# A change to a kernel

A Trainium2 kernel in raw Bass. Each change is traced through the code before it is run; then its result is given, and at the end why.

## The inputs

From the reference program:

~~~python
kernel_name = 'mk_adaln_attn_ffn_d1_seqx_r8_5a3939'
~~~

The reference program's inputs, by name, type and shape:

~~~text
x: float32 [32, 32, 512]
itok_B_0_30: int32 [32]
itok_B_0_7: int32 [32]
L0_cond_weights: float32 [32, 32, 32]
L0_attn_wq: float32 [512, 512]
L0_attn_wk: float32 [512, 512]
L0_attn_wv: float32 [512, 512]
L0_attn_wo: float32 [512, 512]
L0_cond2_W: float32 [512, 512]
L0_cond2_Wr: float32 [8, 512]
L0_cond2_A: float32 [8, 16, 512]
L0_cond2_B: float32 [8, 512, 16]
L0_ffn_up: float32 [16, 32, 128]
L0_ffn_down: float32 [16, 128, 32]
L0_ffn_perm: int32 [512]
~~~

## The kernel

This version passes the check below. Parts that the changes do not touch are left out, as marked.

~~~python
from contextlib import ExitStack
import numpy as np
import concourse.bass as bass
from concourse import mybir
F32 = mybir.dt.float32
F32R = mybir.dt.float32r
I32 = mybir.dt.int32
U32 = mybir.dt.uint32
BF16 = mybir.dt.bfloat16
ALU = mybir.AluOpType
ACT = mybir.ActivationFunctionType
AX_X = mybir.AxisListType.X
P = 128
B, T, D = 32, 32, 512
NH, HD = 32, 16
E, R = 8, 16
FH, FD, FM = 16, 32, 128
LANG_BIAS, SCALING = 5.0, 2.0
KC = D // P
TILES = B * T // P
BT = P // T
GT = 2
G = TILES // GT
N = GT * P
HC = P // HD
HG = HC // 2
XS = 2
MASKED = -1.0e30
NEVER = -3.0e38
_AT = {}
_W = 0
for _name, _n in [("ident", P), ("cos", T), ("sin", T), ("causal", T), ("head", HG), ("seq", BT),
                  ("pos", 1), ("expert", E), ("expert16", E)]:
    _AT[_name] = (_W, _W + _n)
    _W += _n
CW = _W
def constants():
    p = np.arange(P)
    c = np.zeros((P, CW), np.float32)
    def put(name, v):
        c[:, _AT[name][0]:_AT[name][1]] = v
# ... lines 42 to 46 left out
    put("cos", np.cos(by_row))
    put("sin", np.where((p % HD < HD // 2)[:, None], -np.sin(by_row), np.sin(by_row)))
    put("causal", np.where(np.arange(T)[None] <= (p % T)[:, None], 0.0, MASKED))
    put("head", (p // HD % HG)[:, None] == np.arange(HG)[None])
    put("seq", (p // T)[:, None] == np.arange(BT)[None])
    put("pos", (p % T)[:, None])
    put("expert", np.arange(E)[None])
    put("expert16", np.arange(E)[None] + 16)
    return c
def build(nc, x, xT, who, wcond, wq, wk, wv, wo, w2b, wr, wa, up, down, perm, consts, cols, rows, out):
    ctx = ExitStack()
    with ctx:
        def sb(name, shape, dt=F32):
            return ctx.enter_context(nc.sbuf_tensor(name, shape, dt))
        def sem(name):
            return ctx.enter_context(nc.semaphore(name))
        WT = {n: sb(f"{n}T", [P, 2, KC, D], F32R) for n in ("wq", "wk", "wv", "wo", "w2")}
# ... lines 64 to 70 left out
        xs = sb("xs", [P, XS, GT, D])
        wg = sb("wg", [P, TILES, T])
        wbd = sb("wbd", [P, GT, BT, T])
        xc = sb("xc", [P, 2, KC, N], F32R)
        qr = sb("qr", [P, KC, N])
        kr = sb("kr", [P, KC, N])
        rot = sb("rot", [P, 2, N])
        kbd = sb("kbd", [P, GT, KC, BT, HG * T])
        vz = sb("vz", [P, 3, NH // 2, 3 * HD])
        pr = sb("pr", [P, 5, NH // 2, T])
        pbd = sb("pbd", [P, 2, NH // 2, BT, T])
        x1 = sb("x1", [P, 2, KC, N], F32R)
        xt = sb("xt", [P, 2, KC, N])
# ... lines 84 to 92 left out
        def rows_of(tile):
            return tile.rearrange("p (c k) -> p c k", c=KC)
# ... lines 95 to 99 left out
        WB = D + P
# ... lines 101 to 108 left out
        def rot_of(g, i):
            return rot_odd if g == 0 and i % 2 else rot[:, :, :]
        def ropes_to(g, i):
            return 4 * g + i if g else min(i + 1, 3)
        kbd_pbd = [kbd[:, i, :, :, :].rearrange("p c b k -> p (c b k)").rearrange("p (h b t) -> p h b t", b=BT, t=T)
                   for i in range(2)]
        def pbd_of(g, t, i):
            return kbd_pbd[i] if (g, t) == (G - 1, 1) else pbd[:, i, :, :, :]
        def pT(i):
            return pr[:, (i - 1) % 5, :, :]
# ... lines 119 to 124 left out
        def cut(*shape):
            n = int(np.prod(shape))
            v = small[:, _s[0]:_s[0] + n]
            _s[0] += n
            return v if len(shape) == 1 else v.rearrange("p (a b) -> p a b", a=shape[0])
        mx, sm = cut(4, NH // 2), cut(4, NH // 2)
        langf = cut(TILES)
# ... lines 132 to 137 left out
        ids = sb("ids", [P, 3, TILES], I32)
        def con(name):
            return cst[:, _AT[name][0]:_AT[name][1]]
        ident = con("ident")
        BANKS = {"A": 2, "S": 2, "F": 4}
        rings = {r: [ctx.enter_context(nc.psum_tensor(f"ps_{r}{i}", [P, 512], F32)) for i in range(n)]
# ... lines 144 to 146 left out
        def A(g, k):
            return "A", 8 * g + k
        def S_at(g):
            return 8 * g - 2 if g else 0
        def S_scores(g, i):
            return "S", S_at(g) + i
        def PVi(g, t):
            return "S", S_at(g) + 4 + (2 if g else 1) * t
        def S_down(g, h):
            return "S", S_at(g + 1) + (5 + 2 * h if g + 1 < G else h)
        F_AT = {}
        def f_fill(*names):
            for name in names:
                F_AT[name] = len(F_AT)
        f_fill(("w2", 0), ("w2", 1), ("w2", 2), ("b", 0), ("w2", 3))
        def f_ffn(g):
            f_fill((g, "LR"), (g, "LH"), (g, "W", 0), (g, "LT"), (g, "W", 1), (g, "GTR"))
            f_fill(*((g, "UP", r, j) for r in range(2) for j in range(4)))
# ... lines 165 to 170 left out
        def Fi(*name):
            return "F", F_AT[name]
        def vz_of(g, t):
            return vz[:, (GT * g + t) % 3, :, :]
        def prep(name, k=0):
            return Fi(name, k)
        def wait_rope(eng, g, i):
            if (g, i) == (0, 3):
                eng.wait_ge(roped_v, 1)
            else:
                eng.wait_ge(roped, ropes_to(g, i))
        def wait_kbd(eng, g, t, c):
            s = (kbd_v, kbd_p)[c % 2] if g else (kbd_p, kbd_v)[c // 2]
            eng.wait_ge(s, 4 * g + 2 * t + (c // 2 if g else c % 2) + 1)
        COND, Q, K_, V = 0, 2, 4, 6
        def bank(item):
            r, n = item
            return rings[r][n % BANKS[r]]
        def wait_free(eng, item):
            r, n = item
            if n >= BANKS[r]:
                eng.wait_ge(free[r][n % BANKS[r]], n // BANKS[r])
        def wait_full(eng, item):
            r, n = item
            eng.wait_ge(full[r][n % BANKS[r]], n // BANKS[r] + 1)
        def wait_read(eng, item):
            r, n = item
            eng.wait_ge(free[r][n % BANKS[r]], n // BANKS[r] + 1)
        W_AT = {"wq": 0, "wk": 2, "wv": 4, "wo": 6, "a": 8, "r": 9}
        def wait_w(eng, name, n=2):
            if name == "wo":
                eng.wait_ge(wo_lo, n)
            else:
                eng.wait_ge(w_lo, W_AT[name] + n - (2 if name in ("a", "r") else 0))
        def wait_scored(eng, n):
            tile, c = n // KC, n % KC
            if c == KC - 1:
                wait_full(eng, S_scores(tile // GT, 2 * (tile % GT) + 1))
            else:
                eng.wait_ge(scored, (KC - 1) * tile + c + 1)
        def wait_pv(eng, n):
            tile, c = n // 4, n % 4
            if c == 3:
                wait_full(eng, PVi(tile // GT, tile % GT))
            else:
                eng.wait_ge(pv_done, 3 * tile + c + 1)
        def s_full(item):
            return full[item[0]][item[1] % BANKS[item[0]]]
        def s_free(item):
            return free[item[0]][item[1] % BANKS[item[0]]]
        d_x = [sem(f"d_x{g}") for g in range(G)]
        d_cst, d_ids, d_permc = sem("d_cst"), sem("d_ids"), sem("d_permc")
        d_w = {n: sem(f"d_{n}") for n in ("wq", "wk", "wv", "wo", "w2b", "a", "r")}
        d_seq, d_rows = sem("d_seq"), sem("d_rows")
        d_wq2 = sem("d_wq2")
        d_xt = [sem(f"d_xt{g}") for g in range(G)]
        d_x1 = [sem(f"d_x1_{g}") for g in range(G)]
        d_up, d_dn, d_wg, d_wgs = sem("d_up"), sem("d_dn"), sem("d_wg"), sem("d_wgs")
        w_hi, w_lo, wo_lo = sem("w_hi"), sem("w_lo"), sem("wo_lo")
        d_out = [sem(f"d_out{g}") for g in range(G)]
        idx_ready = sem("idx_ready")
        setup = sem("setup")
        wbd_ready = sem("wbd_ready")
        vz_zero = sem("vz_zero")
        prep_hi = sem("prep_hi")
        rows_ready = sem("rows_ready")
        d_cols, unperm_ready, y_hi = sem("d_cols"), sem("unperm_ready"), sem("y_hi")
        xc_hi = sem("xc_hi")
        rot_shuf, rot_sin, roped = sem("rot_shuf"), sem("rot_sin"), sem("roped")
        rot_v, roped_v = sem("rot_v"), sem("roped_v")
        kbd_v, kbd_p, scored = sem("kbd_v"), sem("kbd_p"), sem("scored")
        maxed, exped = sem("maxed"), sem("exped")
        mask_ready = sem("mask_ready")
        summed, recip, normed, turned = sem("summed"), sem("recip"), sem("normed"), sem("turned")
        pbd_zero, pbd_a, pv_done = sem("pbd_zero"), sem("pbd_a"), sem("pv_done")
        pbd_v, kbd_zero = sem("pbd_v"), sem("kbd_zero")
        o_hi = sem("o_hi")
        x1_hi, x1_low = sem("x1_hi"), sem("x1_low")
        gstep, gex_ready = sem("gstep"), sem("gex_ready")
        gap, gexp = sem("gap"), sem("gexp")
        hg_hi, hg_ready = sem("hg_hi"), sem("hg_ready")
        x_d = x.rearrange("(g t b) c d -> g (b c) t d", g=G, t=GT)
        out_d = out.rearrange("(g c p) n -> g p c n", g=G, p=P)
        w_d = {"wq": wq, "wk": wk, "wv": wv, "wo": wo}
        block = ctx.enter_context(nc.Block())
        @block.sync
        def _(sp):
            def load_x(g):
                sp.dma_start(xs[:, g % XS, :, :], x_d[g]).then_inc(d_x[g], 16)
            def load_xt(g):
                sp.dma_start(xt[:, g % 2, :, :], xT[g]).then_inc(d_xt[g], 16)
            def load_w(name):
                sp.dma_start(raw[name], w_d[name].rearrange("(c p) k -> p c k", p=P)).then_inc(d_w[name], 16)
            sp.dma_start(cst[:, :], consts).then_inc(d_cst, 16)
            wq_rows = wq.rearrange("(c p) k -> p c k", p=P)
            sp.dma_start(raw["wq"][:, 0:2, :], wq_rows[:, 0:2, :]).then_inc(d_w["wq"], 16)
            load_x(0)
            sp.dma_start(raw["wq"][:, 2:4, :], wq_rows[:, 2:4, :]).then_inc(d_wq2, 16)
            sp.wait_ge(d_wg, 16 * GT)
            load_w("wk")
            load_w("wv")
            sp.wait_ge(d_seq, 16)
            sp.dma_start(rows, seq_rows).then_inc(d_rows, 16)
            load_x(1)
            sp.wait_ge(d_rows, 16)
            sp.dma_start(wg[:, GT:TILES, :],
                         rows.rearrange("(t b) (c d) -> (b c) t d", b=BT, c=T)[:, GT:TILES, :]).then_inc(d_wgs, 16)
            wait_w(sp, "wk")
            load_w("wo")
            sp.dma_start(raw_a, wa.rearrange("(c p) k -> p c k", p=P)).then_inc(d_w["a"], 16)
            sp.dma_start(upw[:, :, :], up).then_inc(d_up, 16)
            sp.dma_start(dn[:, :, :], down).then_inc(d_dn, 16)
            wait_full(sp, A(0, COND + 1))
            load_x(2)
            load_xt(0)
            wait_w(sp, "wv")
            with nc.allow_non_contiguous_dma(reason="the router's eight columns, once"):
                sp.dma_start(raw_r, wr.rearrange("(c p) k -> p c k", p=P)).then_inc(d_w["r"], 16)
            wait_full(sp, prep("w2", KC - 1))
            load_xt(1)
            wait_full(sp, A(1, COND + 1))
            load_x(3)
            wait_full(sp, A(2, COND + 1))
            sp.dma_start(col_no, cols).then_inc(d_cols, 16)
            for g in range(G - 1):
                for i in range(2):
                    wait_read(sp, Fi(g, "WO", i))
                sp.dma_start(out_d[g], xt[:, g % 2, :, :]).then_inc(d_x1[g], 16)
                if g + 2 < G:
                    sp.wait_ge(d_x1[g], 16)
                    sp.wait_ge(x1_low, 2 * g + 2)
                    load_xt(g + 2)
            for i in range(2):
                at = slice(2 * i, 2 * i + 2)
                wait_read(sp, Fi(G - 1, "UN", i))
                sp.dma_start(out_d[G - 1][:, at, :], xt[:, (G - 1) % 2, at, :]).then_inc(d_out[G - 1], 16)
            for g in range(G):
                sp.wait_ge(d_out[g], 16 * KC if g < G - 1 else 16 * 2)
        @block.gpsimd
        def _(pool):
            pool.memset(vz[:, :, :, :], 0.0).then_inc(vz_zero, 1)
            def cond_rows(t):
                pool.indirect_dma_start(out=wg[:, t, :], out_offset=None,
                                        in_=wcond.rearrange("s c d -> (s c) d"),
                                        in_offset=bass.IndirectOffsetOnAxis(ap=idx[:, t:t + 1], axis=0)
                                        ).then_inc(d_wg, 16)
            def cond_seqs():
                pool.indirect_dma_start(out=seq_rows, out_offset=None,
                                        in_=wcond.rearrange("s c d -> s (c d)"),
                                        in_offset=bass.IndirectOffsetOnAxis(
                                            ap=ids[0:B, 2, 0:1].bitcast(U32), axis=0)
                                        ).then_inc(d_seq, 16)
            def perm_rows():
                for c in range(KC):
                    pool.indirect_dma_start(out=raw_w2b[c], out_offset=None, in_=w2b,
                                            in_offset=bass.IndirectOffsetOnAxis(
                                                ap=permc[:, c:c + 1].bitcast(U32), axis=0)
                                            ).then_inc(d_w["w2b"], 16)
            def rope(g, i):
                dst = (qr, kr)[i // 2][:, 2 * (i % 2):2 * (i % 2) + 2, :].rearrange("p c (b d) -> p (c b) d", d=T)
                rv = rot_of(g, i).rearrange("p c (b d) -> p (c b) d", d=T)
                pool.wait_ge(rot_shuf, ropes_to(g, i))
                pool.tensor_tensor(rv, rv, con("sin").unsqueeze(1).to_broadcast([P, 2 * N // T, T]),
                                   ALU.mult).then_inc(rot_sin, 1)
                pool.wait_ge(rot_sin, ropes_to(g, i))
                wait_read(pool, A(g, (Q, K_)[i // 2] + i % 2))
                pool.tensor_tensor(dst, dst, rv, ALU.add).then_inc(roped, 1)
            def k_blocks(g, t, c):
                n = 8 * g + 4 * t + c
                wait_rope(pool, g, 2 + c // 2)
                if g == 0 and t == 1:
                    wait_full(pool, prep("w2", KC - 1))
                if g:
                    wait_scored(pool, n - GT * KC)
                kv = kr[:, c, P * t:P * t + P].rearrange("p (b s) -> p b s", b=BT)
                pool.tensor_tensor(
                    kbd[:, t, c, :, :].rearrange("p b (h s) -> p b h s", h=HG),
                    kv.unsqueeze(2).to_broadcast([P, BT, HG, T]),
                    con("head").unsqueeze(1).unsqueeze(3).to_broadcast([P, BT, HG, T]),
                    ALU.mult).then_inc(kbd_p, 1)
            def kbd_zeros(t):
                wait_full(pool, S_scores(G - 1, 2 * t + 1))
                pool.memset(kbd[:, t, :, :, :], 0.0).then_inc(kbd_zero, 1)
            def wo_los():
                for h in range(2):
                    rows = slice(2 * h, 2 * h + 2)
                    pool.wait_ge(w_hi, W_AT["wo"] + h + 1)
                    pool.tensor_tensor(WT["wo"][:, 1, rows, :], raw["wo"][:, rows, :],
                                       WT["wo"][:, 0, rows, :].bitcast(F32), ALU.subtract).then_inc(wo_lo, 1)
            def add_rows(g):
                pool.wait_ge(rows_ready, G - 1)
                pool.wait_ge(d_x1[g], 16)
                for c in range(KC):
                    wait_read(pool, S_down(g, c // 2))
                    pool.indirect_dma_start(out=out, out_offset=bass.IndirectOffsetOnAxis(
                                                ap=row_at[:, g, c:c + 1], axis=0),
                                            in_=y[:, c, :], in_offset=None, compute_op=ALU.add
                                            ).then_inc(d_out[g], 16)
            def norm(g, i):
                n = 4 * g + i
                pool.wait_ge(recip, n + 1)
                pool.tensor_tensor(pr[:, i, :, :], pr[:, i, :, :],
                                   mx[:, i, :].unsqueeze(2).to_broadcast([P, NH // 2, T]),
                                   ALU.mult).then_inc(normed, 1)
            pool.wait_ge(idx_ready, 1)
            cond_rows(0)
            cond_rows(1)
            pool.wait_ge(d_ids, 16)
            cond_seqs()
            pool.memset(pbd[:, 1, :, :, :], 0.0).then_inc(pbd_zero, 1)
            pool.wait_ge(d_permc, 16)
            pool.wait_ge(d_w["wk"], 16)
            perm_rows()
            for i in range(3):
                rope(0, i)
            for t in range(GT):
                for c in range(2):
                    k_blocks(0, t, c)
            wait_w(pool, "wq")
            pool.memset(pbd[:, 0, :, :, :], 0.0).then_inc(pbd_zero, 1)
            for g in range(G):
                if g == G - 1:
                    kbd_zeros(0)
                norm(g, 0)
                norm(g, 1)
                if g == G - 1:
                    kbd_zeros(1)
                if g == 0:
                    wo_los()
                if g + 1 < G:
                    rope(g + 1, 0)
                norm(g, 2)
                norm(g, 3)
                if g + 1 < G:
                    for i in range(1, 4):
                        rope(g + 1, i)
                    for t in range(GT):
                        k_blocks(g + 1, t, 1)
                        k_blocks(g + 1, t, 3)
                if g:
                    add_rows(g - 1)
        @block.tensor
        def _(pe):
            def mm3(dst, hi_l, lo_l, hi_r, lo_r, start, stop, skip=False):
                pe.matmul(dst, hi_l, hi_r, start=start, stop=False, skip_group_check=skip)
                pe.matmul(dst, hi_l, lo_r, start=False, stop=False, skip_group_check=skip)
                return pe.matmul(dst, lo_l, hi_r, start=False, stop=stop, skip_group_check=skip)
            def prep_w2(k):
                it = prep("w2", k)
                wait_free(pe, it)
                for c in range(KC):
                    last = pe.transpose(bank(it)[:, P * c:P * c + P], raw_w2b[c][:, P * k:P * k + P], ident)
                last.then_inc(s_full(it), 1)
            def prep_b():
                it = prep("b")
                wait_free(pe, it)
                for c in range(KC):
                    last = pe.transpose(bank(it)[:, P * c:P * c + P], raw_w2b[c][:, D:WB], ident)
                last.then_inc(s_full(it), 1)
            def cond(g, t):
                pe.wait_ge(d_x[g], 16)
                pe.wait_ge(wbd_ready, g + 1)
                it = A(g, COND + t)
                wait_free(pe, it)
                for c in range(KC):
                    last = pe.matmul(bank(it)[:, P * c:P * c + P], xs[:, g % XS, t, P * c:P * c + P],
                                     wbd[:, t, :, :], start=True, stop=True)
                last.then_inc(s_full(it), 1)
            def qk(g, name, first, i):
                W = WT[name]
                if name == "wq" and i == 0:
                    for t in range(GT):
                        wait_read(pe, A(g, COND + t))
                it = A(g, first + i)
                wait_free(pe, it)
                for h in range(2):
                    c = 2 * i + h
                    for k in range(KC):
                        if g == 0 and c == 0 and k % 2 == 0:
                            wait_w(pe, name, k // 2 + 1)
                        last = mm3(bank(it)[:, N * h:N * h + N],
                                   W[:, 0, k, P * c:P * c + P], W[:, 1, k, P * c:P * c + P],
                                   xc[:, 0, k, :], xc[:, 1, k, :], k == 0, k == KC - 1)
                last.then_inc(s_full(it), 1)
            def v(g, t):
                it = A(g, V + t)
                wait_free(pe, it)
                W = WT["wv"]
                for k in range(KC):
                    last = mm3(bank(it)[:, :], xc[:, 0, k, P * t:P * t + P], xc[:, 1, k, P * t:P * t + P],
                               W[:, 0, k, :], W[:, 1, k, :], k == 0, k == KC - 1)
                last.then_inc(s_full(it), 1)
            def scores(g, t):
                its = [S_scores(g, 2 * t + r) for r in range(2)]
                if g == 0 and t == 0:
                    pe.wait_ge(mask_ready, 2)
                for it in its:
                    wait_free(pe, it)
                    pe.matmul(bank(it)[:, :], ident_b[:, :], mask_b[:, :].unsqueeze(1).to_broadcast([P, NH // 2, T]),
                              start=True, stop=False, skip_group_check=True)
                wait_rope(pe, g, 3)
                for c in range(KC):
                    wait_kbd(pe, g, t, c)
                    for b in range(BT):
                        at = P * t + T * b
                        for r in range(2):
                            rows = slice(P // 2 * r, P // 2 * r + P // 2)
                            last = pe.matmul(bank(its[r])[T * b:T * b + T, P * c:P * c + P],
                                             qr[rows, c, at:at + T], kbd[rows, t, c, b, :], start=False, stop=True,
                                             skip_group_check=True)
                            if c == KC - 1 and b == BT - 1:
                                last.then_inc(s_full(its[r]), 1)
                    if c < KC - 1:
                        last.then_inc(scored, 1)
            def pv(g, t, c):
# ... lines 486 to 493 left out
                for e in range(2):
                    for j in range(4):
                        last = pe.matmul(bank(it)[32 * j:32 * j + 32, P * c:P * c + P],
                                         vz_of(g, t)[:, 4 * c + j, HD * e:HD * e + 2 * HD],
                                         pbd_of(g, t, c // 2)[:, HC * (c % 2) + 2 * j + e, :, :],
                                         start=(e == 0), stop=(e == 1), skip_group_check=True)
                last.then_inc(pv_done if c < KC - 1 else s_full(it), 1)
            def wo_proj(g, i):
                it = Fi(g, "WO", i)
# ... lines 503 to 513 left out
            def lora_down(g):
                lr, lh = Fi(g, "LR"), Fi(g, "LH")
                wait_free(pe, lr)
                wait_free(pe, lh)
                for i in range(2):
                    pe.wait_ge(x1_low, 2 * g + i + 1)
                    for it, m, w in ((lr, E, rT), (lh, P, aT)):
                        for k in (2 * i, 2 * i + 1):
                            last = mm3(bank(it)[0:m, 0:N], w[:, 0, k, :], w[:, 1, k, :],
                                       x1[:, 0, k, :], x1[:, 1, k, :], k == 0, k == KC - 1)
                        if i == 1:
                            last.then_inc(s_full(it), 1)
            def turn_logits(g):
                it = Fi(g, "LT")
                wait_free(pe, it)
                wait_read(pe, Fi(g, "LR"))
                for t in range(GT):
                    last = pe.transpose(bank(it)[:, E * t:E * t + E], lg[:, P * t:P * t + P], ident[0:E, 0:E])
                last.then_inc(s_full(it), 1)
            def turn_gates(g):
                it = Fi(g, "GTR")
                wait_free(pe, it)
                pe.wait_ge(gex_ready, g + 1)
                for t in range(GT):
                    last = pe.transpose(bank(it)[:, P * t:P * t + P],
                                        gex[:, t, :, :].rearrange("p e r -> p (e r)"), ident)
                last.then_inc(s_full(it), 1)
            def experts_base(g, c):
                it = Fi(g, "W", c // 2)
                if c % 2 == 0:
                    wait_free(pe, it)
                W, h = WT["w2"], c % 2
                for k in range(KC):
                    mm3(bank(it)[:, N * h:N * h + N], W[:, 0, k, P * c:P * c + P], W[:, 1, k, P * c:P * c + P],
                        x1[:, 0, k, :], x1[:, 1, k, :], h == 0 and k == 0, False, skip=True)
            def experts_lora(g, i):
                it = Fi(g, "W", i)
                pe.wait_ge(hg_ready, g + 1)
                for h in range(2):
                    c = 2 * i + h
                    last = mm3(bank(it)[:, N * h:N * h + N], bT[:, 0, P * c:P * c + P], bT[:, 1, P * c:P * c + P],
                               hg[:, 0, :], hg[:, 1, :], False, h == 1, skip=True)
                last.then_inc(s_full(it), 1)
            def ffn_up(g, r):
                wait_read(pe, Fi(g, "W", r))
                for c in (2 * r, 2 * r + 1):
                    for j in range(4):
                        it = Fi(g, "UP", r, j)
                        if c % 2 == 0:
                            wait_free(pe, it)
                        at = slice(FD * j, FD * j + FD)
                        last = pe.matmul(bank(it)[:, N * (c % 2):N * (c % 2) + N], upw[at, c, :], x2[at, c, :],
                                         start=True, stop=True)
                        if c % 2:
                            last.then_inc(s_full(it), 1)
            def ffn_down(g, c):
                it = S_down(g, c // 2)
                if c % 2 == 0:
                    wait_free(pe, it)
                    for j in range(4):
                        wait_read(pe, Fi(g, "UP", c // 2, j))
                for j in range(4):
                    last = pe.matmul(bank(it)[32 * j:32 * j + 32, N * (c % 2):N * (c % 2) + N],
                                     dn[:, 4 * c + j, :], act[:, c // 2, j, c % 2, :],
                                     start=True, stop=True)
                if c % 2:
                    last.then_inc(s_full(it), 1)
# ... lines 581 to 612 left out
            for g in range(G):
# ... lines 614 to 627 left out
                if more:
                    qk(g + 1, "wq", Q, 1)
                else:
                    for c in range(KC):
                        pv(g, 0, c)
# ... lines 633 to 649 left out
                elif more:
# ... lines 651 to 667 left out
                    pv(g, 1, 3)
                else:
                    ffn_up(g - 1, 0)
                    ffn_up(g - 1, 1)
# ... lines 672 to 684 left out
                if g == 0:
                    wait_read(pe, prep("w2", KC - 1))
                    wait_read(pe, prep("b"))
                    wait_w(pe, "r", 1)
                    pe.wait_ge(d_up, 16)
                    pe.wait_ge(d_dn, 16)
            lora_down(G - 1)
            experts_base(G - 1, 0)
# ... lines 693 to 709 left out
        def _(sc):
            def copy(dst, src):
                return sc.activation(dst, src, ACT.Copy)
            def w_his(name, src, dst, landed):
                for h, got in enumerate(landed):
                    if got is not None:
                        sc.wait_ge(got, 16)
                    rows = slice(KC // len(landed) * h, KC // len(landed) * h + KC // len(landed))
                    copy(dst[:, 0, rows, :], src[:, rows, :]).then_inc(w_hi, 1)
            def blocks(g):
                sc.wait_ge(d_wgs, 16)
                wait_full(sc, A(g - 1, COND + 1))
                for b in range(BT):
                    i = sc.activation(wbd[:, :, b, :], wg[:, GT * g:GT * g + GT, :], ACT.Copy,
                                      scale=con("seq")[:, b:b + 1])
                i.then_inc(wbd_ready, 1)
            def turned_hi(it, dst):
                wait_full(sc, it)
                copy(dst, bank(it)[:, :]).then_inc(prep_hi, 1)
            def cond_hi(g, t):
                it = A(g, COND + t)
                wait_full(sc, it)
                copy(xc[:, 0, :, P * t:P * t + P], bank(it)[:, :].rearrange("p (c n) -> p c n", c=KC)
                     ).then_inc(xc_hi, 1)
            def v_out(g, t):
                it = A(g, V + t)
                if g == 0 and t == 0:
                    sc.wait_ge(vz_zero, 1)
                if GT * g + t >= 3:
                    wait_full(sc, PVi(*divmod(GT * g + t - 3, GT)))
                wait_full(sc, it)
                dst = vz_of(g, t).rearrange("p q (s f) -> p q s f", f=HD)[:, :, 0:3:2, :]
                copy(dst, bank(it)[:, :].rearrange("p (q s f) -> p q s f", s=2, f=HD)).then_inc(s_free(it), 1)
            def exp(g, i):
                wait_read(sc, S_scores(g, i))
                sc.activation(pr[:, i, :, :], pr[:, i, :, :], ACT.Exp, scale=float(HD) ** -0.5
                              ).then_inc(exped, 1)
            def gate_exp(g):
                sc.wait_ge(gap, g + 1)
                sc.activation(e2, e2, ACT.Exp).then_inc(gexp, 1)
            def gelu_table(g):
                sc.activation(unused[:, g:g + 1], con("pos"), ACT.Gelu)
            def h_out(g):
                it = Fi(g, "LH")
                wait_full(sc, it)
                copy(hs, bank(it)[:, 0:N]).then_inc(s_free(it), 1)
            def probs_block(g, t, i):
# ... lines 757 to 760 left out
                elif n >= 2:
                    wait_pv(sc, 2 * (n - 2) + 1)
                else:
                    sc.wait_ge(pbd_zero, 2)
                for b in range(BT if g < G - 1 else 2):
                    at = slice(T * b, T * b + T)
                    last = copy(pbd_of(g, t, i)[at, :, b, :], pT(2 * t + i)[at, :, :])
                last.then_inc(pbd_a, 1)
            def split_hi(it, dst, s):
                wait_full(sc, it)
                copy(dst, bank(it)[:, :].rearrange("p (c n) -> p c n", n=dst.shape[-1])).then_inc(s, 1)
            def gelu(g, r):
                for j in range(4):
                    it = Fi(g, "UP", r, j)
                    wait_full(sc, it)
                    if g and j == 0:
                        wait_full(sc, S_down(g - 1, r))
                    sc.activation(act[:, r, j, :, :], bank(it)[:, :].rearrange("p (h n) -> p h n", h=2), ACT.Gelu
                                  ).then_inc(s_free(it), 1)
            def x2_out(g):
                for i in range(2):
                    it = Fi(g, "W", i)
                    wait_full(sc, it)
                    copy(x2[:, 2 * i:2 * i + 2, :], bank(it)[:, :].rearrange("p (c n) -> p c n", n=N)
                         ).then_inc(s_free(it), 1)
            def y_out(g, i):
                it = S_down(g, i)
                wait_full(sc, it)
                if g:
                    sc.wait_ge(d_out[g - 1], 16 * KC)
                copy(y[:, 2 * i:2 * i + 2, :], bank(it)[:, :].rearrange("p (c n) -> p c n", n=N)
                     ).then_inc(s_free(it), 1)
            def y_his(i):
                wait_full(sc, Fi(G - 1, "WO", 1))
                split_hi(S_down(G - 1, i), y2[:, 0, 2 * i:2 * i + 2, :], y_hi)
            def o_out(g, t):
                if g + 1 < G:
                    wait_full(sc, A(g + 1, V + t))
                split_hi(PVi(g, t), attn[:, 0, :, P * t:P * t + P], o_hi)
            def x1_out(g, i):
                wait_read(sc, Fi(g, "WO", i))
                copy(x1[:, 0, 2 * i:2 * i + 2, :], xt[:, g % 2, 2 * i:2 * i + 2, :]).then_inc(x1_hi, 1)
# ... lines 803 to 806 left out
            cond_hi(0, 1)
            w_his("wk", raw["wk"], WT["wk"], (d_w["wk"], None))
            w_his("wv", raw["wv"], WT["wv"], (d_w["wv"], None))
            blocks(1)
            for k in range(KC - 1):
                turned_hi(prep("w2", k), WT["w2"][:, 0, k, :])
            turned_hi(prep("b"), bT[:, 0, :])
            w_his("wo", raw["wo"], WT["wo"], (d_w["wo"], None))
            v_out(0, 0)
            turned_hi(prep("w2", KC - 1), WT["w2"][:, 0, KC - 1, :])
# ... lines 817 to 823 left out
            for g in range(G):
# ... lines 825 to 840 left out
                if not more:
# ... lines 842 to 847 left out
                    y_out(g - 1, 1)
                else:
                    if g:
                        probs_block(g, 0, 0)
                        gelu(g - 1, 0)
                        probs_block(g, 0, 1)
                        gelu(g - 1, 1)
                    probs_block(g, 1, 0)
                    v_out(g + 1, 0)
                    o_out(g, 0)
                    if g:
                        y_out(g - 1, 0)
                    probs_block(g, 1, 1)
                    v_out(g + 1, 1)
                    if g:
                        y_out(g - 1, 1)
                    o_out(g, 1)
                x1_out(g, 0)
                if g + 2 < G:
                    wait_full(sc, Fi(g, "WO", 1))
                    cond_hi(g + 2, 0)
                x1_out(g, 1)
                if g + 2 < G:
                    cond_hi(g + 2, 1)
            h_out(G - 1)
            gate_exp(G - 1)
            gelu_table(G - 1)
            x2_out(G - 1)
            gelu(G - 1, 0)
            gelu(G - 1, 1)
            y_his(0)
            y_his(1)
        @block.vector
        def _(ve):
            steps = [0]
            def step(ins):
                steps[0] += 1
                ins.then_inc(setup, 1)
                ve.wait_ge(setup, steps[0])
            def split_lo(it, hi, lo, s_hi, n_hi):
                ve.wait_ge(s_hi, n_hi)
                src = bank(it)[:, 0:hi.free_size()]
                if len(hi.shape) == 3:
                    src = src.rearrange("p (c n) -> p c n", n=hi.shape[-1])
                wait_full(ve, it)
                ve.tensor_tensor(lo, src, hi.bitcast(F32), ALU.subtract).then_inc(s_free(it), 1)
            def w_los(name, src, dst, n, halves=(0, 1)):
                for h in halves[:n]:
                    rows = slice(KC // n * h, KC // n * h + KC // n)
                    ve.wait_ge(w_hi, W_AT[name] + h + 1)
                    ve.tensor_tensor(dst[:, 1, rows, :], src[:, rows, :], dst[:, 0, rows, :].bitcast(F32),
                                     ALU.subtract).then_inc(w_lo, 1)
            def w2_los(*ks):
                for k in ks:
                    split_lo(prep("w2", k), WT["w2"][:, 0, k, :], WT["w2"][:, 1, k, :], prep_hi,
                             k + 1 if k < KC - 1 else KC + 1)
            def cond_lo(g, t):
                at = slice(P * t, P * t + P)
                split_lo(A(g, COND + t), xc[:, 0, :, at], xc[:, 1, :, at], xc_hi, GT * g + t + 1)
            def blocks(g):
                ve.wait_ge(*((d_wgs, 16) if g else (d_wg, 16 * GT)))
                if g:
                    wait_full(ve, A(g - 1, COND + 1))
                for b in range(BT):
                    i = ve.tensor_scalar(wbd[:, :, b, :], wg[:, GT * g:GT * g + GT, :],
                                         con("seq")[:, b:b + 1], None, ALU.mult)
                i.then_inc(wbd_ready, 1)
            def rope(g, i):
                n = 4 * g + i
                it = A(g, (Q, K_)[i // 2] + i % 2)
                dst = (qr, kr)[i // 2][:, 2 * (i % 2):2 * (i % 2) + 2, :].rearrange("p c (b d) -> p (c b) d", d=T)
                src = bank(it)[:, :]
                wait_full(ve, it)
                if n > 1:
                    ve.wait_ge(roped, n - 1)
                if (g, i) == (0, 2):
                    ve.wait_ge(d_rows, 16)
                half = HD // 2
                order = [(j + half) if j % HD < half else (j - half) for j in range(32)]
                ve.stream_shuffle(rot_of(g, i).rearrange("p c n -> p (c n)"), src, order
                                  ).then_inc(rot_v if (g, i) == (0, 3) else rot_shuf, 1)
                ve.tensor_tensor(dst, src.rearrange("p (c d) -> p c d", d=T),
                                 con("cos").unsqueeze(1).to_broadcast([P, 2 * N // T, T]), ALU.mult
                                 ).then_inc(s_free(it), 1)
                if (g, i) == (0, 3):
                    rv = rot_of(g, i).rearrange("p c (b d) -> p (c b) d", d=T)
                    ve.wait_ge(rot_v, 1)
                    ve.tensor_tensor(rv, rv, con("sin").unsqueeze(1).to_broadcast([P, 2 * N // T, T]),
                                     ALU.mult).then_inc(rot_v, 1)
                    ve.wait_ge(rot_v, 2)
                    wait_read(ve, it)
                    ve.tensor_tensor(dst, dst, rv, ALU.add).then_inc(roped_v, 1)
            def k_blocks(g, t, c):
                n = 8 * g + 4 * t + c
                wait_rope(ve, g, 2 + c // 2)
                if g == 0 and t == 1:
                    wait_full(ve, prep("w2", KC - 1))
                if g:
                    wait_scored(ve, n - GT * KC)
                kv = kr[:, c, P * t:P * t + P].rearrange("p (b s) -> p b s", b=BT)
                ve.tensor_tensor(
                    kbd[:, t, c, :, :].rearrange("p b (h s) -> p b h s", h=HG),
                    kv.unsqueeze(2).to_broadcast([P, BT, HG, T]),
                    con("head").unsqueeze(1).unsqueeze(3).to_broadcast([P, BT, HG, T]),
                    ALU.mult).then_inc(kbd_v, 1)
            def max_shift(g, i):
                it = S_scores(g, i)
                n = 4 * g + i
                src = bank(it)[:, :].rearrange("p (h s) -> p h s", s=T)
                wait_full(ve, it)
                ve.tensor_reduce(mx[:, i, :], src, AX_X, ALU.max).then_inc(maxed, 1)
                ve.wait_ge(maxed, n + 1)
                ve.tensor_tensor(pr[:, i, :, :], src, mx[:, i, :].unsqueeze(2).to_broadcast([P, NH // 2, T]),
                                 ALU.subtract).then_inc(s_free(it), 1)
            def sums(g, i):
                n = 4 * g + i
                ve.wait_ge(exped, n + 1)
                ve.tensor_reduce(sm[:, i, :], pr[:, i, :, :], AX_X, ALU.add).then_inc(summed, 1)
                ve.wait_ge(summed, n + 1)
                ve.reciprocal(mx[:, i, :], sm[:, i, :]).then_inc(recip, 1)
            def turn(g, i):
                ve.wait_ge(normed, 4 * g + i + 1)
                if i:
                    ve.wait_ge(turned, 4 * g + i)
                ve.transpose(pT(i), pr[:, i, :, :]).then_inc(turned, 1)
            def probs_half(t, i):
                ve.wait_ge(turned, 4 * (G - 1) + 2 * t + i + 1)
                if t:
                    ve.wait_ge(kbd_zero, i + 1)
                else:
                    wait_pv(ve, 8 * (G - 1) + 2 * i - 3)
                for b in range(2, BT):
                    at = slice(T * b, T * b + T)
                    last = ve.tensor_copy(pbd_of(G - 1, t, i)[at, :, b, :], pT(2 * t + i)[at, :, :])
                last.then_inc(pbd_v, 1)
            def o_lo(g, t):
                at = slice(P * t, P * t + P)
                o = attn
                split_lo(PVi(g, t), o[:, 0, :, at], o[:, 1, :, at], o_hi, GT * g + t + 1)
            def add_x(g, i):
                it = Fi(g, "WO", i)
                half = xt[:, g % 2, 2 * i:2 * i + 2, :]
                wait_full(ve, it)
                ve.wait_ge(d_xt[g], 16)
                ve.tensor_tensor(half, bank(it)[:, :].rearrange("p (c n) -> p c n", n=N), half, ALU.add
                                 ).then_inc(s_free(it), 1)
            def x1_lo(g, i):
                at = slice(2 * i, 2 * i + 2)
                ve.wait_ge(x1_hi, 2 * g + i + 1)
                ve.tensor_tensor(x1[:, 1, at, :], xt[:, g % 2, at, :], x1[:, 0, at, :].bitcast(F32), ALU.subtract
                                 ).then_inc(x1_low, 1)
            def unpermuter():
                wait_full(ve, A(G - 1, Q + 1))
                ve.wait_ge(d_cols, 16)
                for c in range(KC):
                    ve.tensor_scalar(unperm[:, c, :], col_no, permf[:, c:c + 1], None, ALU.is_equal
                                     ).then_inc(unperm_ready, 1)
            def y_lo(i):
                split_lo(S_down(G - 1, i), y2[:, 0, 2 * i:2 * i + 2, :], y2[:, 1, 2 * i:2 * i + 2, :], y_hi, i + 1)
            def add_ffn(i):
                it = Fi(G - 1, "UN", i)
                half = xt[:, (G - 1) % 2, 2 * i:2 * i + 2, :]
                wait_full(ve, it)
                ve.tensor_tensor(half, bank(it)[:, :].rearrange("p (c n) -> p c n", n=N), half, ALU.add
                                 ).then_inc(s_free(it), 1)
            def logits_out(g):
                it = Fi(g, "LR")
                wait_full(ve, it)
                ve.tensor_copy(lg, bank(it)[0:E, 0:N]).then_inc(s_free(it), 1)
            gsteps = [0]
            def gate(ins):
                gsteps[0] += 1
                ins.then_inc(gstep, 1)
                ve.wait_ge(gstep, gsteps[0])
            def gates_top(g):
                it = Fi(g, "LT")
                wide = [P, GT, E]
                def w(v):
                    return v.unsqueeze(2).to_broadcast(wide)
                experts_, experts16 = (con(n).unsqueeze(1).to_broadcast(wide) for n in ("expert", "expert16"))
                wait_full(ve, it)
                ve.tensor_tensor(L, bank(it)[:, 0:GT * E].rearrange("p (t e) -> p t e", t=GT),
                                 bias[:, GT * g:GT * g + GT, :], ALU.add).then_inc(s_free(it), 1)
                wait_read(ve, it)
                for src, m, oh in ((L, m1, oh1), (L2, m2, oh2)):
                    gate(ve.tensor_reduce(m, src, AX_X, ALU.max))
                    gate(ve.tensor_tensor(eq, src, w(m), ALU.is_equal))
                    gate(ve.scalar_tensor_tensor(out=cand, in0=eq, scalar=-16.0, in1=experts16,
                                                 op0=ALU.mult, op1=ALU.add))
                    gate(ve.tensor_reduce(i1, cand, AX_X, ALU.min))
                    gate(ve.tensor_tensor(oh, experts_, w(i1), ALU.is_equal))
                    if oh is oh1:
                        gate(ve.scalar_tensor_tensor(out=L2, in0=oh1, scalar=NEVER, in1=L,
                                                     op0=ALU.mult, op1=ALU.add))
                ve.tensor_tensor(e2, m2, m1, ALU.subtract).then_inc(gap, 1)
            def gates_out(g):
                def w(v):
                    return v.unsqueeze(2).to_broadcast([P, GT, E])
                ve.wait_ge(gexp, g + 1)
                gate(ve.tensor_scalar(g2, e2, 1.0, None, ALU.add))
                gate(ve.reciprocal(g1, g2))
                gate(ve.tensor_tensor(g2, e2, g1, ALU.mult))
                gate(ve.tensor_tensor(oh1, oh1, w(g1), ALU.mult))
                gate(ve.tensor_tensor(oh2, oh2, w(g2), ALU.mult))
                gate(ve.tensor_tensor(cand, oh1, oh2, ALU.add))
                ve.tensor_scalar(gex, cand.unsqueeze(3).to_broadcast([P, GT, E, R]), SCALING, None,
                                 ALU.mult).then_inc(gex_ready, 1)
            def gate_h(g):
                it = Fi(g, "GTR")
                wait_full(ve, it)
                wait_read(ve, Fi(g, "LH"))
                ve.tensor_tensor(hgf, bank(it)[:, 0:N], hs, ALU.mult).then_inc(s_free(it), 1)
                wait_read(ve, it)
                ve.tensor_copy(hg[:, 0, :], hgf).then_inc(hg_hi, 1)
                ve.wait_ge(hg_hi, g + 1)
                ve.tensor_tensor(hg[:, 1, :], hgf, hg[:, 0, :].bitcast(F32), ALU.subtract).then_inc(hg_ready, 1)
            ve.wait_ge(d_ids, 16)
            ve.wait_ge(d_cst, 16)
            ve.tensor_scalar(idx[:, :], ids[:, 0, :], float(T), con("pos"), ALU.mult, ALU.add).then_inc(idx_ready, 1)
            step(ve.tensor_copy(langf, ids[:, 1, :]))
            step(ve.tensor_tensor(bias, con("expert").unsqueeze(1).to_broadcast([P, TILES, E]),
                                  langf.unsqueeze(2).to_broadcast([P, TILES, E]), ALU.is_equal))
            step(ve.tensor_scalar(bias, bias, LANG_BIAS, None, ALU.mult))
            ve.tensor_copy(mask_b[:, :], con("causal")).then_inc(mask_ready, 1)
            ve.tensor_copy(ident_b[:, :], ident).then_inc(mask_ready, 1)
            ve.wait_ge(d_permc, 16)
            step(ve.tensor_copy(permf, permc[:, :]))
            for g in range(G - 1):
                ve.tensor_scalar(row_at[:, g, :], permc[:, :], 1.0, float(D * g), ALU.mult, ALU.add
                                 ).then_inc(rows_ready, 1)
            w_los("wq", raw["wq"], WT["wq"], 2, (0,))
            blocks(0)
            w_los("wq", raw["wq"], WT["wq"], 2, (1,))
            cond_lo(0, 0)
            cond_lo(0, 1)
            w_los("wk", raw["wk"], WT["wk"], 2)
            rope(0, 0)
            rope(0, 1)
            w_los("wv", raw["wv"], WT["wv"], 2, (0,))
            rope(0, 2)
            w_los("wv", raw["wv"], WT["wv"], 2, (1,))
            rope(0, 3)
            k_blocks(0, 0, 2)
            k_blocks(0, 0, 3)
            w2_los(0)
            max_shift(0, 0)
            max_shift(0, 1)
            k_blocks(0, 1, 2)
            k_blocks(0, 1, 3)
            sums(0, 0)
            sums(0, 1)
            w2_los(1)
            cond_lo(1, 0)
            turn(0, 0)
            cond_lo(1, 1)
            turn(0, 1)
            for g in range(G):
                more = g + 1 < G
                if g and not more:
                    max_shift(g, 0)
                    max_shift(g, 1)
                    logits_out(g - 1)
                    sums(g, 0)
                    sums(g, 1)
                    gates_top(g - 1)
                    turn(g, 0)
                    turn(g, 1)
                    max_shift(g, 2)
                    gates_out(g - 1)
                    probs_half(0, 0)
                    probs_half(0, 1)
                    max_shift(g, 3)
                    gate_h(g - 1)
                    sums(g, 2)
                    sums(g, 3)
                    o_lo(g, 0)
                elif g:
                    max_shift(g, 0)
                    max_shift(g, 1)
                    logits_out(g - 1)
                    gates_top(g - 1)
                    max_shift(g, 2)
                    gates_out(g - 1)
                    max_shift(g, 3)
                    sums(g, 0)
# ... lines 1133 to 1139 left out
                    rope(g + 1, 1)
                else:
                    w2_los(2)
                    max_shift(0, 2)
# ... lines 1144 to 1152 left out
                if g == 0:
                    rope(1, 2)
                    blocks(2)
                    rope(1, 3)
                    o_lo(0, 0)
# ... lines 1158 to 1164 left out
                elif more:
                    if g + 2 < G:
                        blocks(g + 2)
                    rope(g + 1, 2)
                    rope(g + 1, 3)
# ... lines 1170 to 1174 left out
                    o_lo(g, 1)
                else:
                    probs_half(1, 0)
                    probs_half(1, 1)
# ... lines 1179 to 1196 left out
_INS = ["x", "xT", "ids", "L0_cond_weights", "L0_attn_wq", "L0_attn_wk", "L0_attn_wv", "L0_attn_wo", "w2b",
        "L0_cond2_Wr", "L0_cond2_A", "L0_ffn_up", "L0_ffn_down", "L0_ffn_perm"]
def laid_out(inputs):
    a = {n: np.asarray(inputs[n]) for n in inputs}
    a["xT"] = a["x"].reshape(G, N, KC, P).transpose(0, 3, 2, 1)
    heads = np.array([(16 * r + 4 * c + h) * HD + d for c in range(KC) for r in range(2) for h in range(HG)
                      for d in range(HD)])
    seq_at = (BT * np.arange(TILES)[None] + (np.arange(P) // T)[:, None])
    of_seq = np.broadcast_to(a["itok_B_0_30"][np.arange(P) % B][:, None], (P, TILES))
    a["ids"] = np.stack([a["itok_B_0_30"][seq_at], a["itok_B_0_7"][seq_at], of_seq], axis=1)
    for n in ("L0_attn_wq", "L0_attn_wk"):
# ... lines 1208 to 1216 left out
def kernel(**inputs):
# ... lines 1218 to 1222 left out
    def give(name, a):
        a = np.ascontiguousarray(a)
        arrays[name] = a
        args.append(nc.dram_tensor(name, a.shape, mybir.dt.from_np(a.dtype), kind="ExternalInput").ap())
# ... lines 1227 to 1231 left out
    args.append(nc.dram_tensor("rows", (B, T * T), F32, kind="Internal").ap())
    args.append(nc.dram_tensor("out_0", (G * D, N), F32, kind="ExternalOutput").ap())
# ... lines 1234 to 1237 left out
~~~

## The check

Each version is built for the chip and then run in the instruction-level simulator with its race detector on. The run must end, and the outputs must be finite and agree with the reference within bounds. A version can fail by a data race, a semaphore race, a deadlock, NaN or inf, wrong values, a read of memory that it has not written, or a refusal by the build. The simulator fills memory that was never written with NaN and refuses most reads of bytes that still belong to an earlier tile.

## Change 1, to the kernel above

~~~diff
--- before.py
+++ after.py
@@ -225,7 +225,7 @@
         d_wq2 = sem("d_wq2")
         d_xt = [sem(f"d_xt{g}") for g in range(G)]
         d_x1 = [sem(f"d_x1_{g}") for g in range(G)]
-        d_up, d_dn, d_wg, d_wgs = sem("d_up"), sem("d_dn"), sem("d_wg"), sem("d_wgs")
+        d_up, d_dn, d_wgs, d_wg = sem("d_up"), sem("d_dn"), sem("d_wgs"), [sem(f"d_wg{t}") for t in range(GT)]
         w_hi, w_lo, wo_lo = sem("w_hi"), sem("w_lo"), sem("wo_lo")
         d_out = [sem(f"d_out{g}") for g in range(G)]
         idx_ready = sem("idx_ready")
@@ -266,7 +266,8 @@
             sp.dma_start(raw["wq"][:, 0:2, :], wq_rows[:, 0:2, :]).then_inc(d_w["wq"], 16)
             load_x(0)
             sp.dma_start(raw["wq"][:, 2:4, :], wq_rows[:, 2:4, :]).then_inc(d_wq2, 16)
-            sp.wait_ge(d_wg, 16 * GT)
+            for t in range(GT):
+                sp.wait_ge(d_wg[t], 16)
             load_w("wk")
             load_w("wv")
             sp.wait_ge(d_seq, 16)
@@ -313,7 +314,7 @@
                 pool.indirect_dma_start(out=wg[:, t, :], out_offset=None,
                                         in_=wcond.rearrange("s c d -> (s c) d"),
                                         in_offset=bass.IndirectOffsetOnAxis(ap=idx[:, t:t + 1], axis=0)
-                                        ).then_inc(d_wg, 16)
+                                        ).then_inc(d_wg[t], 16)
             def cond_seqs():
                 pool.indirect_dma_start(out=seq_rows, out_offset=None,
                                         in_=wcond.rearrange("s c d -> s (c d)"),
@@ -429,7 +430,7 @@
                 last.then_inc(s_full(it), 1)
             def cond(g, t):
                 pe.wait_ge(d_x[g], 16)
-                pe.wait_ge(wbd_ready, g + 1)
+                pe.wait_ge(wbd_ready, g + 2 if g else t + 1)
                 it = A(g, COND + t)
                 wait_free(pe, it)
                 for c in range(KC):
@@ -904,10 +905,14 @@
             def cond_lo(g, t):
                 at = slice(P * t, P * t + P)
                 split_lo(A(g, COND + t), xc[:, 0, :, at], xc[:, 1, :, at], xc_hi, GT * g + t + 1)
+            def first_blocks(t):
+                ve.wait_ge(d_wg[t], 16)
+                for b in range(BT):
+                    i = ve.tensor_scalar(wbd[:, t, b, :], wg[:, t, :], con("seq")[:, b:b + 1], None, ALU.mult)
+                i.then_inc(wbd_ready, 1)
             def blocks(g):
-                ve.wait_ge(*((d_wgs, 16) if g else (d_wg, 16 * GT)))
-                if g:
-                    wait_full(ve, A(g - 1, COND + 1))
+                ve.wait_ge(d_wgs, 16)
+                wait_full(ve, A(g - 1, COND + 1))
                 for b in range(BT):
                     i = ve.tensor_scalar(wbd[:, :, b, :], wg[:, GT * g:GT * g + GT, :],
                                          con("seq")[:, b:b + 1], None, ALU.mult)
@@ -1076,7 +1081,8 @@
                 ve.tensor_scalar(row_at[:, g, :], permc[:, :], 1.0, float(D * g), ALU.mult, ALU.add
                                  ).then_inc(rows_ready, 1)
             w_los("wq", raw["wq"], WT["wq"], 2, (0,))
-            blocks(0)
+            first_blocks(0)
+            first_blocks(1)
             w_los("wq", raw["wq"], WT["wq"], 2, (1,))
             cond_lo(0, 0)
             cond_lo(0, 1)
~~~

### Trace

1. Hunks in order.
 - `d_wg` changes from one semaphore to a list of `GT` = 2.
 - sync: one wait at 32 becomes a wait at 16 on each entry.
 - gpsimd: `cond_rows(t)` increments `d_wg[t]`.
 - tensor: `cond(g, t)` waits for `wbd_ready` at `t + 1` for g = 0, and at `g + 2` otherwise.
 - vector: a new `first_blocks(t)` writes `wbd[:, t, b, :]` from `wg[:, t, :]`, and `blocks(g)` loses its g = 0 branch.
 - vector start: `blocks(0)` becomes `first_blocks(0)` and `first_blocks(1)`.

2. Names and unpacking. `TILES` = 32·32/128 = 8, so `G` = 4 and `GT` = 2. The new line `d_up, d_dn, d_wgs, d_wg = sem("d_up"), sem("d_dn"), sem("d_wgs"), [...]` has four targets and four values. The semaphore names become `d_wg0` and `d_wg1`; the printed names `d_wgs`, `d_w...` and `d_wq2` do not collide with them. One semaphore is added. The printed lists come to well under a hundred, and the Trainium skill (Architecture, the big picture) gives 256 per core. Every printed use of the old scalar `d_wg` (sync, gpsimd, vector) is converted.

3. The DMA counts. `cond_rows(0)` and `cond_rows(1)` each run once, each adding 16 to its own semaphore. Can the wait on `d_wg[0]` at 16 be met before all of `wg[:, 0, :]` landed? The Trainium skill's DMA page says that two transfers sharing a semaphore can fill each other's partial counts, and that only the full 16 means the data landed. With one semaphore per transfer, only `cond_rows(0)` can bring `d_wg[0]` to 16. Had the single semaphore been kept with a wait at 16, that would have been a fault; the list closes it.

4. The sync waits. `sp.wait_ge(d_wg[t], 16)` for t = 0 and 1 covers the same two transfers as the old 32. `load_w("wk")` and what follows still begin after both gathers. The gathers depend on `idx_ready`, which vector increments after `d_ids` and `d_cst`. The constants load is issued by sync ahead of its wait. The line that issues the `ids` load is not printed, and it is untouched. No new cycle appears.

5. First writes of `wbd`. For t = 0, vector waits for `d_wg[0]`, then b = 0..3 write `wbd[:, 0, b, :]`, four blocks of 32 columns, and the last instruction increments to 1. For t = 1 it waits for `d_wg[1]`, writes `wbd[:, 1, b, :]`, and increments to 2. Together these are all the elements that `blocks(0)` wrote with `wbd[:, :, b, :]`. Output and input are both `[128, 32]` fp32 in SBUF, and the scalar is `con("seq")[:, b:b + 1]`, a `[P, 1]` fp32 operand, legal for a vector `tensor_scalar`. `cst` is present, since vector waited for `d_cst` at its start.

6. Does the increment on b = 3 cover b = 0..2? VectorE is strict FIFO by the Trainium skill's PSUM page, with the increment fired on completion of the instruction that carries it. Its VectorE page adds that the next op normally starts only after the pipe empties. That page's warning concerns a same-engine read after write; none of the four instructions reads what another wrote. All start on partition 0 and each has one tensor input, so the two-quadrant hang does not arise.

7. The early start of tensor. `cond(0, 0)` waits for 1 and reads `wbd[:, 0, :, :]` and `xs[:, 0, 0, ...]`. Meanwhile vector may write `wbd[:, 1, ...]` and the second gather may fill `wg[:, 1, :]`. Do they share bytes? The middle index differs in both buffers, so the ranges are disjoint in each partition. `cond(0, 1)` waits for 2, which follows the write of `wbd[:, 1]`. `xs` is covered by `d_x[0]` at 16 for both tiles.

8. Full count of `wbd_ready`. Increments: `first_blocks(0)` gives 1, `first_blocks(1)` gives 2, scalar's `blocks(1)` gives 3, vector's `blocks(2)` in the g == 0 branch gives 4, and `blocks(g + 2)` at g = 1 gives 5. At g = 2, `g + 2 < G` is false. Waits: g = 0 at 1 and 2; g = 1 at 3; g = 2 at 4; g = 3 at 5. Each value is reached, and by the increment of its own group.

9. Can another increment satisfy a wait early? Scalar's `blocks(1)` first runs `wait_full(sc, A(g - 1, COND + 1))`, that is A(0, 1), filled by `cond(0, 1)` after tensor passed `wbd_ready` at 2. So scalar's increment cannot stand in for value 1 or 2. Vector's `blocks(2)` waits for A(1, 1), filled after tensor passed 3, so 4 comes after scalar's 3. `blocks(3)` waits for A(2, 1), after 4. Each change of incrementing engine is chained through tensor.

10. Overwrites of `wbd`. Scalar's `blocks(1)` writes both t halves. Its wait for A(0, 1) follows `cond(0, 1)`, and matmuls complete in program order, so `cond(0, 0)` has finished reading provided it precedes on the queue. The tensor prologue, lines 581 to 612, is left out and untouched, so its call order cannot be read. The earlier vector writes are ordered too, because tensor waited for 2 before filling A(0, 1).

11. The removed branch in vector `blocks`. The remaining printed vector calls are `blocks(2)` and `blocks(g + 2)` with g = 1. For these, the unconditional `d_wgs` wait and `wait_full(ve, A(g - 1, COND + 1))` are exactly the former g ≠ 0 path. No printed call with g = 0 remains, so A(-1, ...) is never formed. Scalar has its own `blocks`.

12. PSUM at the start. `cond(0, 0)` fills A item 0, bank 0; `cond(0, 1)` fills item 1, bank 1. Scalar's first read of bank 0 may now overlap tensor's write of bank 1, different banks, so no collision by the Trainium skill. The vector `split_lo` waits for `xc_hi` before reading the same bank. `qk(0, "wq", Q, 0)` goes to item 2, bank 0, after `wait_read` on both COND items.

13. Deadlock by vector order. `first_blocks(0)` and `first_blocks(1)` wait only for gathers, which gpsimd issues after `idx_ready`, incremented earlier on vector. Neither waits for tensor or scalar, so nothing can circle.

14. Weighing. No fault was found. The riskiest new access is `cond(0, 0)` reading `wbd[:, 0]` while `first_blocks(1)` is still running; the separate index `t` and `wbd_ready` at `t + 1` close it, and the shifted `g + 2` matches the extra increment. What is left is a hidden use of `d_wg` or `wbd_ready` in an omitted line. The forecast is a pass.

Verdict before the run: it passes the check (chance of passing: 95 in 100).

### Result

The version passed the check. It also gave the right result on a Trainium2 chip.

## Why change 1 passed

A near version failed with a semaphore race:

~~~text
SemaphoreRace: DVE (I-2838) waits for semaphore $143 d_wg >= 16, which can be met by Pool (I-109) (incremented it to 16) and also by Pool (I-112) (incremented it to 32): on hardware the wait may pass after either.
~~~

From that version to this one:

~~~diff
--- before.py
+++ after.py
@@ -226,5 +226,5 @@
         d_xt = [sem(f"d_xt{g}") for g in range(G)]
         d_x1 = [sem(f"d_x1_{g}") for g in range(G)]
-        d_up, d_dn, d_wg, d_wgs = sem("d_up"), sem("d_dn"), sem("d_wg"), sem("d_wgs")
+        d_up, d_dn, d_wgs, d_wg = sem("d_up"), sem("d_dn"), sem("d_wgs"), [sem(f"d_wg{t}") for t in range(GT)]
         w_hi, w_lo, wo_lo = sem("w_hi"), sem("w_lo"), sem("wo_lo")
         d_out = [sem(f"d_out{g}") for g in range(G)]
@@ -267,5 +267,6 @@
             load_x(0)
             sp.dma_start(raw["wq"][:, 2:4, :], wq_rows[:, 2:4, :]).then_inc(d_wq2, 16)
-            sp.wait_ge(d_wg, 16 * GT)
+            for t in range(GT):
+                sp.wait_ge(d_wg[t], 16)
             load_w("wk")
             load_w("wv")
@@ -314,5 +315,5 @@
                                         in_=wcond.rearrange("s c d -> (s c) d"),
                                         in_offset=bass.IndirectOffsetOnAxis(ap=idx[:, t:t + 1], axis=0)
-                                        ).then_inc(d_wg, 16)
+                                        ).then_inc(d_wg[t], 16)
             def cond_seqs():
                 pool.indirect_dma_start(out=seq_rows, out_offset=None,
@@ -906,5 +907,5 @@
                 split_lo(A(g, COND + t), xc[:, 0, :, at], xc[:, 1, :, at], xc_hi, GT * g + t + 1)
             def first_blocks(t):
-                ve.wait_ge(d_wg, 16 * (t + 1))
+                ve.wait_ge(d_wg[t], 16)
                 for b in range(BT):
                     i = ve.tensor_scalar(wbd[:, t, b, :], wg[:, t, :], con("seq")[:, b:b + 1], None, ALU.mult)
~~~

The change lets tensor start on the first tile's condition blocks before the second gather has landed. That needs a wait that is met by the gather of tile 0 alone. In this version `cond_rows(t)` ends with `.then_inc(d_wg[t], 16)`, and `first_blocks(t)` begins with `ve.wait_ge(d_wg[t], 16)`. Each semaphore has one incrementing transfer, so 16 can only mean that this transfer's data is in `wg[:, t, :]`.

The near version kept one `d_wg` and waited at `16 * (t + 1)`. Its message names the vector wait at 16 and the two Pool instructions, I-109 and I-112, either of which can meet it. The rule is in the message, and the Trainium skill's DMA page gives the ground: transfers in flight that share a semaphore can fill each other's partial counts, so a wait for only one of them needs that transfer to have its own semaphore. The old kernel shared one semaphore safely because it waited only for `16 * GT`, the sum of both.

The second count is sound too. `wbd_ready` gets two increments for g = 0 and one for each later g, and `pe.wait_ge(wbd_ready, g + 2 if g else t + 1)` asks for 1, 2, 3, 4 and 5. Each later `blocks` first waits for a bank that tensor fills after passing the previous value.

The trace in hindsight. Step 3 decided it: it gave the partial-count hazard and named the list of semaphores as what closes it, which the near version's message bears out. Step 14 ranked the early read of `wbd[:, 0]` as riskiest instead; that place is sound, but the near failure lay in the `d_wg` wait. Recounted, the `wbd_ready` increments 1 to 5 and the waits of steps 8 and 9 agree with the code. Step 10 rested on the left-out tensor prologue for the order of the two `cond` calls, step 4 on the unprinted `ids` load, and step 14 left hidden uses of `d_wg` or `wbd_ready` open; the pass shows no fault from these in the simulator, and the chip run gave the right result.

To carry over. When a wait for all of several DMAs in flight together is split so that work starts after the first, check that each DMA increments its own semaphore, since a partial total on a shared one can be met by either. Then recount every wait on the semaphore that the split producer increments.
